# A change to a kernel

A Trainium2 kernel in Tile for eight cores. Each change is traced through the code before it is run; then its result is given, and at the end why.

## The inputs

From the reference program:

~~~python
kernel_name = 'mk_prb_d1_jaxref_r4_b132f3'
~~~

The reference program's inputs, by name, type and shape, before any split over the cores:

~~~text
L0_attn_x: bfloat16 [4, 2048, 256]
L0_attn_Wq: bfloat16 [256, 1024]
L0_attn_bq: bfloat16 [1024]
L0_attn_Wk: bfloat16 [256, 1024]
L0_attn_bk: bfloat16 [1024]
L0_attn_Wv: bfloat16 [256, 1024]
L0_attn_bv: bfloat16 [1024]
L0_attn_Wo: bfloat16 [1024, 256]
L0_attn_bo: bfloat16 [256]
L0_ffn_Wq: bfloat16 [256, 256]
L0_ffn_routers: bfloat16 [255, 256]
L0_ffn_leaf_keys: bfloat16 [256, 256]
L0_ffn_leaf_values: bfloat16 [256, 256]
L0_ffn_Wout_w: bfloat16 [256, 256]
L0_ffn_Wout_b: bfloat16 [256]
~~~

## The kernel

This version passes the check below.

~~~python
import concourse.bass as bass
import concourse.tile as tile
from concourse import mybir
from concourse.libnrt import get_dma_mask_from_physical, logical_to_physical_core_id
BF = mybir.dt.bfloat16
F32 = mybir.dt.float32
ACTF = mybir.ActivationFunctionType
ALU = mybir.AluOpType
EPS_LN = 1e-5
EPS_DEN = 1e-6
E1 = 2.718281828459045
NCH = 8
NARM = 128
GROUPS = [(0, 2), (2, 4), (4, 5), (5, 6), (6, 7), (7, 8)]
def input_shard_spec():
    return {"L0_attn_x": (("core_a", "core_b"), "hbm", None)}
def _peer(arm, rank):
    base = arm.logical - arm.logical % 8
    phys = logical_to_physical_core_id(base + rank, arm.node_id_4)
    return phys % 8, arm.pa.rid, get_dma_mask_from_physical(int(arm) % 128, phys)
def kernel(tc, ins, outs):
    nc = tc.nc
    x = ins["L0_attn_x"]
    out = outs[0]
    outv = out.rearrange("b (h c p) f -> (b h) p c f", h=2, c=NCH, p=128)
    row = lambda b: b.rearrange("(o n) -> o n", o=1)
    with (
        tc.sbuf_pool(name="sb", bufs=1) as sb,
        tc.sbuf_pool(name="wk", bufs=3) as wk,
        tc.manual_schedule(),
    ):
        X = sb.tile([128, NCH, 256], BF, name="X")
        xv = x.rearrange("b (c p) f -> p (b c) f", p=128)
        W = {n: sb.tile([128, 2, 1024], BF, name="W" + n) for n in "kvq"}
        R = {n: sb.tile([128, 1024], BF, name="R" + n) for n in "kv"}
        R["q"] = R["k"]
        brow = {n: sb.tile([1, 1024], BF, name="brow" + n) for n in "kv"}
        brow["q"] = brow["k"]
        Wo = sb.tile([128, 8, 256], BF, name="Wo")
        FWq = sb.tile([128, 2, 256], BF, name="FWq")
        RT_n = sb.tile([128, 2, 256], BF, name="RT_n")
        LV = sb.tile([128, 2, 256], BF, name="LV")
        WO2 = sb.tile([128, 2, 256], BF, name="WO2")
        b1 = sb.tile([128, 256], BF, name="b1")
        b2 = sb.tile([128, 256], BF, name="b2")
        ident = sb.tile([128, 128], BF, name="ident")
        mask = sb.tile([128, 2, 4, 128], BF, name="mask")
        neg1 = sb.tile([128, 1], F32, name="neg1")
        epsln = sb.tile([128, 1], F32, name="epsln")
        junk = sb.tile([128, 1], F32, name="junk")
        Rst = sb.tile([128, 8, 65], BF, name="Rst")
        XN = sb.tile([128, NCH, 256], BF, name="XN")
        Vx = sb.tile([128, NCH, 16, 65], BF, name="Vx")
        nc.sync.dma_start(out=X[:, 0:2, :], in_=xv[:, 0:2, :])
        nc.scalar.dma_start(out=X[:, 2:4, :], in_=xv[:, 2:4, :])
        nc.sync.dma_start(out=X[:, 4:6, :], in_=xv[:, 4:6, :])
        nc.scalar.dma_start(out=X[:, 6:8, :], in_=xv[:, 6:8, :])
        nc.vector.memset(neg1[:], -1.0)
        nc.vector.memset(epsln[:], EPS_LN / (E1 * E1))
        nc.vector.memset(XN[:, :, 0:1], 1.0)
        nc.vector.memset(RT_n[:, 1, :], 0.0)
        nc.scalar.activation(out=junk[:], in_=epsln[:], func=ACTF.Sqrt, bias=epsln[:])
        nc.gpsimd.memset(ident[:], 1.0)
        nc.gpsimd.affine_select(out=ident[:], in_=ident[:], pattern=[[1, 128]], compare_op=ALU.is_equal,
                                fill=0.0, base=0, channel_multiplier=-1)
        kv = lambda w: w.rearrange("(k p) n -> p k n", p=128)
        def load_w(n, eng):
            w, b = ins["L0_attn_W" + n], ins["L0_attn_b" + n]
            eng.dma_start(out=W[n][:], in_=kv(w))
            eng.dma_start(out=R[n][:], in_=w[0:1, :].to_broadcast([128, 1024]))
            eng.dma_start(out=brow[n][:], in_=row(b))
        wkd = ins["L0_attn_Wk"]
        for h in range(2):
            hs = slice(h * 512, (h + 1) * 512)
            nc.sync.dma_start(out=W["k"][:, :, hs], in_=kv(wkd)[:, :, hs])
            nc.sync.dma_start(out=R["k"][:, hs], in_=wkd[0:1, hs].to_broadcast([128, 512]))
            if h == 0:
                nc.sync.dma_start(out=brow["k"][:], in_=row(ins["L0_attn_bk"]))
        rt = ins["L0_ffn_routers"]
        nc.gpsimd.dma_start(out=RT_n[:, 0, :], in_=rt[0:128, :])
        nc.gpsimd.dma_start(out=RT_n[0:127, 1, :], in_=rt[128:255, :])
        nc.gpsimd.dma_start(out=LV[:], in_=kv(ins["L0_ffn_leaf_values"]))
        nc.gpsimd.dma_start(out=WO2[:], in_=kv(ins["L0_ffn_Wout_w"]))
        nc.gpsimd.dma_start(out=FWq[:], in_=kv(ins["L0_ffn_Wq"]))
        nc.gpsimd.memset(Rst[:], 0.0)
        nc.gpsimd.memset(Vx[:, :, :, 64:65], 1.0)
        load_w("v", nc.sync)
        nc.sync.dma_start(out=b1[:], in_=row(ins["L0_attn_bo"]).to_broadcast([128, 256]))
        nc.sync.dma_start(out=b2[:], in_=row(ins["L0_ffn_Wout_b"]).to_broadcast([128, 256]))
        nc.sync.dma_start(out=Wo[:], in_=ins["L0_attn_Wo"].rearrange("(t p) n -> p t n", p=128))
        land = [sb.tile([128, 8, b - a, 256], BF, name=f"land{g}") for g, (a, b) in enumerate(GROUPS)]
        with tc.collective(replica_groups=[list(range(8))],
                           shared_outs=[Rst[:]] + [l[:] for l in land], sems=1 + len(GROUPS)) as cc:
            p8_cm = tc.psum_pool(name="p8", bufs=4)
            p8 = p8_cm.__enter__()
            tick = [0]
            def bank(shape, dt, name, tag=None):
                if tag is None:
                    tag = "an"[tick[0] % 2]
                    tick[0] += 1
                return p8.tile(shape, dt, name=name, tag=tag)
            xnT = sb.tile([128, 2, 1024], BF, name="xnT")
            st6 = sb.tile([128, NCH, 6], F32, name="st6")
            mv = sb.tile([128, NCH, 2], F32, name="mv")
            rs = sb.tile([128, NCH], F32, name="rs")
            def warm(n):
                pw = bank([128, 512], F32, "warm")
                for i in range(n):
                    nc.tensor.matmul(pw[:, 0:128], lhsT=ident[:], rhs=ident[:], start=True, stop=True)
            def ln_a(h):
                cr = range(4 * h, 4 * h + 4)
                for c in cr:
                    nc.vector.bn_stats(out=st6[:, c, :], in_=X[:, c, :])
                    if c % 4:
                        nc.vector.bn_aggr(out=mv[:, c - 1, :], in_=st6[:, c - 1, :])
                nc.vector.bn_aggr(out=mv[:, 4 * h + 3, :], in_=st6[:, 4 * h + 3, :])
                nc.scalar.activation(out=rs[:, 4 * h:4 * h + 4], in_=mv[:, 4 * h:4 * h + 4, 1], func=ACTF.Sqrt,
                                     bias=epsln[:], scale=1.0 / (E1 * E1))
            def ln_b(h):
                h0 = 4 * h
                nc.vector.reciprocal(rs[:, h0:h0 + 4], rs[:, h0:h0 + 4])
                for c in range(h0, h0 + 4):
                    nc.vector.tensor_scalar(out=XN[:, c, 1:256], in0=X[:, c, 1:256], scalar1=mv[:, c, 0:1],
                                            scalar2=rs[:, c:c + 1], op0=ALU.subtract, op1=ALU.mult)
            def ln_c(q):
                ptx = bank([128, 2, 2, 128], BF, "ptx")
                for ci in range(2):
                    for k in range(2):
                        nc.tensor.transpose(ptx[:, k, ci, :], XN[:, 2 * q + ci, k * 128:(k + 1) * 128], ident[:])
                dst = xnT[:, :, q * 256:(q + 1) * 256]
                src = ptx[:].rearrange("p k c t -> p k (c t)")
                if q >= 2:
                    nc.vector.tensor_copy(dst, src)
                else:
                    nc.scalar.copy(dst, src)
                if q == 1:
                    nc.scalar.activation(out=junk[:], in_=neg1[:], func=ACTF.Exp, bias=neg1[:])
            ff = {}
            G = sb.tile([128, 2, 256], BF, name="G")
            P = sb.tile([128, 2, 256], BF, name="P")
            def transpose_w(src):
                p = bank([128, 2, 2, 128], BF, "pw")
                for k in range(2):
                    for m in range(2):
                        nc.tensor.transpose(p[:, k, m, :], src[:, m, k * 128:(k + 1) * 128], ident[:])
                return p
            def evac_w(p, name):
                d = sb.tile([128, 2, 256], BF, name=name)
                nc.scalar.copy(d[:], p[:].rearrange("p k m n -> p k (m n)"))
                return d
            def prep_w(n, eng, h0=0, h1=1024):
                w = h1 - h0
                eng.tensor_tensor(out=W[n][:, :, h0:h1], in0=W[n][:, :, h0:h1],
                                  in1=R[n][:, h0:h1].unsqueeze(1).to_broadcast([128, 2, w]), op=ALU.subtract)
                eng.tensor_scalar(
                    out=W[n][0:1, 0, h0:h1], in0=brow[n][:, h0:h1], scalar1=0.0 if n == "v" else 1.0, scalar2=E1,
                    op0=ALU.add, op1=ALU.mult)
            fq = sb.tile([128, 2, 256], BF, name="fq")
            f0 = sb.tile([128, 2], F32, name="f0")
            warm(36)
            wtr = [transpose_w(RT_n), transpose_w(LV)]
            warm(8)
            ln_a(0)
            ln_a(1)
            ln_b(0)
            ln_b(1)
            for q in range(4):
                ln_c(q)
                if q == 1:
                    wtr.append(transpose_w(WO2))
            prep_w("k", nc.gpsimd, 0, 256)
            prep_w("k", nc.gpsimd, 256, 512)
            prep_w("k", nc.gpsimd, 512, 1024)
            load_w("q", nc.sync)
            nc.vector.tensor_copy(f0[:], FWq[:, :, 0])
            for k in range(2):
                nc.vector.tensor_scalar(out=fq[:, k, :], in0=FWq[:, k, :], scalar1=f0[:, k:k + 1], scalar2=None,
                                        op0=ALU.subtract)
            prep_w("v", nc.gpsimd)
            prep_w("q", nc.gpsimd)
            bs = sb.tile([128, 256], F32, name="bs")
            nc.gpsimd.tensor_tensor(out=bs[:], in0=b1[:], in1=b2[:], op=ALU.add)
            nc.gpsimd.tensor_scalar_mul(bs[:], bs[:], 1.0 / 128)
            nc.gpsimd.memset(mask[:], 1.0)
            nc.gpsimd.affine_select(out=mask[:], in_=mask[:], pattern=[[0, 2], [0, 4], [1, 128]], compare_op=ALU.is_ge,
                                    fill=0.0, base=0, channel_multiplier=-1)
            cs = lambda c: slice(c * 128, (c + 1) * 128)
            KT = sb.tile([128, 8, 1024], BF, name="KT")
            QT = sb.tile([128, 8, 1024], BF, name="QT")
            def proj(w, dst, t):
                for half in range(2):
                    hs = slice(half * 512, (half + 1) * 512)
                    ps = bank([128, 512], F32, "psj")
                    for k in range(2):
                        nc.tensor.matmul(ps[:], lhsT=w[:, k, t * 128:(t + 1) * 128], rhs=xnT[:, k, hs],
                                         start=(k == 0), stop=(k == 1))
                    e = wk.tile([128, 512], BF, name="e")
                    nc.scalar.activation(out=e[:], in_=ps[:], func=ACTF.Exp, scale=1.0 / E1)
                    nc.vector.scalar_tensor_tensor(out=dst[:, t, hs], in0=e[:], scalar=E1, in1=ps[:],
                                                   op0=ALU.min, op1=ALU.max)
            def ffn_g2():
                pg = bank([128, 2, 256], F32, "pg")
                for cb in range(2):
                    for k in range(2):
                        nc.tensor.matmul(pg[:, cb, :], lhsT=fq[:, k, cb * 128:(cb + 1) * 128], rhs=ff["rtT"][:, k, :],
                                         start=(k == 0), stop=(k == 1))
                nc.vector.tensor_copy(G[:], pg[:])
            lvs = sb.tile([128, 2, 2, 128], BF, name="lvs")
            def ffn_p1():
                pair = ff["lvT"][:].rearrange("p k (n two) -> p k n two", two=2)
                nc.gpsimd.tensor_tensor(out=lvs[:, :, 0, :], in0=pair[:, :, :, 1], in1=pair[:, :, :, 0], op=ALU.add)
                nc.gpsimd.tensor_tensor(out=lvs[:, :, 1, :], in0=pair[:, :, :, 1], in1=pair[:, :, :, 0], op=ALU.subtract)
            def ffn_p2():
                pp = bank([128, 2, 256], F32, "pp")
                for mb in range(2):
                    for k in range(2):
                        nc.tensor.matmul(pp[:, mb, :], lhsT=lvs[:, k, mb, :], rhs=ff["woT"][:, k, :],
                                         start=(k == 0), stop=(k == 1))
                nc.vector.scalar_tensor_tensor(out=P[:, 0, :], in0=pp[:, 0, :], scalar=1.0 / 256, in1=bs[:],
                                               op0=ALU.mult, op1=ALU.add)
                nc.vector.tensor_scalar_mul(P[:, 1, :], pp[:, 1, :], 1.0 / 256)
            T = sb.tile([128, NCH, 128], F32, name="T")
            t7T = sb.tile([128, 1024], BF, name="t7T")
            def gates(h):
                pz = bank([128, 4, 128], F32, "pz")
                for ci in range(4):
                    c = 4 * h + ci
                    for k in range(2):
                        nc.tensor.matmul(pz[:, ci, 0:127], lhsT=xnT[:, k, cs(c)], rhs=G[:, k, 0:127],
                                         start=(k == 0), stop=(k == 1))
                nc.scalar.activation(out=T[:, 4 * h:4 * h + 4, 0:127], in_=pz[:, :, 0:127], func=ACTF.Tanh,
                                     scale=0.5 / E1)
            def gates7(h):
                hs = slice(h * 512, (h + 1) * 512)
                pz = bank([128, 512], F32, "pz7")
                for k in range(2):
                    nc.tensor.matmul(pz[:], lhsT=G[:, k, 127:255], rhs=xnT[:, k, hs], start=(k == 0), stop=(k == 1))
                nc.scalar.activation(out=t7T[:, hs], in_=pz[:], func=ACTF.Tanh, scale=0.5 / E1)
            lp = [sb.tile([128, NCH, 1 << l], BF, name=f"lp{l}") for l in range(8)]
            nc.gpsimd.memset(lp[0][:], 1.0)
            tm = sb.tile([128, NCH, 64], F32, name="tm")
            def tree(l):
                n = 1 << l
                nv = lp[l + 1][:].rearrange("p c (n two) -> p c n two", two=2)
                tl = T[:, :, n - 1:2 * n - 1]
                m = tm[:, :, 0:n]
                nc.gpsimd.tensor_tensor(out=m, in0=tl, in1=lp[l][:], op=ALU.mult)
                nc.gpsimd.tensor_tensor(out=nv[:, :, :, 1], in0=lp[l][:], in1=m, op=ALU.add)
                nc.gpsimd.tensor_tensor(out=nv[:, :, :, 0], in0=lp[l][:], in1=m, op=ALU.subtract)
            lpT = sb.tile([128, 2, 1024], BF, name="lpT")
            def lptr(h):
                hs = slice(h * 512, (h + 1) * 512)
                pl = bank([128, 4, 128], BF, "pl")
                for ci in range(4):
                    nc.tensor.transpose(pl[:, ci, :], lp[7][:, 4 * h + ci, :], ident[:])
                nc.scalar.copy(lpT[:, 0, hs], pl[:].rearrange("p c t -> p (c t)"))
                nc.gpsimd.tensor_tensor(out=lpT[:, 1, hs], in0=t7T[:, hs], in1=lpT[:, 0, hs], op=ALU.mult)
            Sb = sb.tile([128, NCH, 8, 65], BF, name="Sb")
            Sf = [sb.tile([128, 8, 65], F32, name=f"Sf{i}") for i in range(5)]
            KTOK = {}
            def ktr(c):
                ptk = bank([128, 8, 128], BF, "ptk")
                for t in range(8):
                    nc.tensor.transpose(ptk[:, t, :], KT[:, t, cs(c)], ident[:])
                kt = wk.tile([128, 8, 128], BF, name="kt")
                if c in (0, 7):
                    nc.vector.tensor_copy(kt[:], ptk[:])
                else:
                    nc.scalar.copy(kt[:], ptk[:])
                KTOK[c] = kt
            def vproj(c):
                for half in range(2):
                    ps = bank([128, 512], F32, "psv")
                    for k in range(2):
                        nc.tensor.matmul(ps[:], lhsT=xnT[:, k, cs(c)], rhs=W["v"][:, k, half * 512:(half + 1) * 512],
                                         start=(k == 0), stop=(k == 1))
                    vsrc, vdst = ps[:].rearrange("p (h e) -> p h e", e=64), Vx[:, c, 8 * half:8 * half + 8, 0:64]
                    if c in (2, 4, 6):
                        nc.vector.tensor_scalar_mul(vdst, vsrc, 1.0 / E1)
                    else:
                        nc.scalar.mul(vdst, vsrc, 1.0 / E1)
            def state(c):
                kt = KTOK.pop(c)
                for a in range(2):
                    asl = slice(4 * a, 4 * a + 4)
                    ps = bank([128, 4, 65], F32, "pst")
                    for p in range(4):
                        t = 4 * a + p
                        for par in range(2):
                            nc.tensor.matmul(ps[par * 64:(par + 1) * 64, p, :],
                                             lhsT=kt[:, t, par * 64:(par + 1) * 64],
                                             rhs=Vx[:, c, 2 * t + par, :], start=True, stop=True)
                    cur = Sf[c % 5][:, asl] if c < NCH - 1 else Sb[:, c, asl]
                    if c == 0:
                        nc.vector.tensor_copy(cur, ps[:])
                    else:
                        nc.vector.tensor_tensor(out=cur, in0=ps[:], in1=Sf[(c - 1) % 5][:, asl], op=ALU.add)
                if c < NCH - 2:
                    nc.gpsimd.tensor_copy(Sb[:, c, :, :], Sf[c % 5][:])
            def kp(t):
                proj(W["k"], KT, t)
                if t < 3:
                    n_ = ("rtT", "lvT", "woT")[t]
                    ff[n_] = evac_w(wtr[t], n_)
                if t == 4:
                    ffn_g2()
            def tr(*ls):
                for l in ls:
                    tree(l)
            def st2(c):
                state(c)
                state(c + 1)
            def gt(h):
                gates(h)
                gates7(h)
            Q = lambda t: proj(W["q"], QT, t)
            for t in range(7):
                kp(t)
            V, T_ = vproj, ktr
            SP = sb.tile([128, NCH, 8, 65], BF, name="SP")
            def mk_sp(c):
                if c:
                    (nc.vector if c < 3 else nc.gpsimd).tensor_tensor(out=SP[:, c], in0=Sb[:, c - 1], in1=Rst[:], op=ALU.add)
            UL = [(0, 0), (1, 0), (0, 1), (1, 1)] + [(c, g) for c in range(2, NCH) for g in range(2)]
            F = sb.tile([128, NCH, 256], BF, name="F")
            AM, ON, OT, PF = {}, {}, {}, {}
            def scores(u):
                c, g = UL[u]
                pa = [bank([128, 4, 128], F32, "pa", "a") for _ in range(2)]
                for p in range(4):
                    t = 4 * g + p
                    for par in range(2):
                        rows = slice(par * 64, par * 64 + 64)
                        nc.tensor.matmul(pa[par][:, p, :], lhsT=KT[rows, t, cs(c)], rhs=QT[rows, t, cs(c)],
                                         start=True, stop=True)
                am = wk.tile([128, 2, 4, 128], BF, name="am", bufs=4)
                dv = u == 1 or (3 < u < 14 and u % 2 == 0)
                if dv:
                    nc.vector.tensor_tensor(out=am[:, 0], in0=pa[0][:], in1=mask[:, 0], op=ALU.mult)
                for par in range(1 if dv else 0, 2):
                    nc.scalar.copy(am[:, par], pa[par][:])
                    nc.gpsimd.affine_select(out=am[:, par], in_=am[:, par], pattern=[[0, 4], [1, 128]],
                                            compare_op=ALU.is_ge, fill=0.0, base=0, channel_multiplier=-1)
                AM[u] = am
            V(0); kp(7); V(1); V(2); T_(0); gt(0); Q(0); gt(1); ffn_p1(); tr(0, 1, 2, 3, 4, 5, 6); Q(1)
            T_(1); Q(2); st2(0); ffn_p2(); Q(3); T_(2); V(3); Q(4); T_(3); V(4); st2(2); T_(4); V(5); T_(5); Q(5); lptr(0); st2(4); Q(6); lptr(1)
            V(6); T_(6); V(7); T_(7); scores(0); st2(6)
            for arm in tc.SwitchCoreId([mybir.EngineType.Pool], n=NARM):
                r = arm.logical % 8
                if r % 2 == 0:
                    pid, rid, m = _peer(arm, r + 1)
                    cc.remote_dma(Rst[:], Sb[:, NCH - 1, :, :], remote_sem=cc.sems[0], pid=pid,
                                  routing_id=rid, dma_engine_mask=m)
                else:
                    src = logical_to_physical_core_id(arm.logical - 1, arm.node_id_4)
                    m = get_dma_mask_from_physical(src, int(arm) % 128)
                    cc.wait_inc(cc.sems[0], bin(m).count("1"), acquire=[Rst[:]])
            def inter(u, v=None):
                c, g = UL[u]
                first = v is None
                if first:
                    v = [bank([128, 4, 65], F32, "pn", "n") for _ in range(2)]
                for p in range(4):
                    t = 4 * g + p
                    for par in range(2):
                        rows = slice(par * 64, par * 64 + 64)
                        nc.tensor.matmul(v[par][:, p, :], lhsT=QT[rows, t, cs(c)],
                                         rhs=(SP[rows, c, t, :] if c else Rst[rows, t, :]),
                                         start=first and p == 0, stop=not first and p == 3)
                return v
            def intra(u, v=None):
                c, g = UL[u]
                am = AM.pop(u)
                first = v is None
                if first:
                    v = [bank([128, 4, 65], F32, "pn", "n") for _ in range(2)]
                for par in range(2):
                    for p in range(4):
                        t = 4 * g + p
                        nc.tensor.matmul(v[par][:, p, :], lhsT=am[:, par, p, :], rhs=Vx[:, c, 2 * t + par, :],
                                         start=first and p == 0, stop=not first and p == 3)
                return v
            def norm(us, vs):
                rden = wk.tile([128, 2, 2, 4], F32, name="rden")
                n = len(us)
                for i, (u, v) in enumerate(zip(us, vs)):
                    c, g = UL[u]
                    if g == 0:
                        ON[c] = wk.tile([128, 16, 64], BF, name="On")
                    for par in range(2):
                        nc.vector.tensor_scalar_add(rden[:, i, par], v[par][:, :, 64], EPS_DEN * E1 * E1)
                nc.vector.reciprocal(rden[:, 0:n], rden[:, 0:n])
                for i, (u, v) in enumerate(zip(us, vs)):
                    c, g = UL[u]
                    onv = ON[c][:, 8 * g:8 * g + 8, :].rearrange("p (b a) e -> p a b e", a=2)
                    for par in range(2):
                        nc.vector.tensor_tensor(out=onv[:, par], in0=v[par][:, :, 0:64],
                                                in1=rden[:, i, par].unsqueeze(2).to_broadcast([128, 4, 64]), op=ALU.mult)
            def otr(u):
                c, g = UL[u]
                po = bank([128, 4, 128], BF, "po", "a")
                Of = ON[c][:].rearrange("p (t a) e -> p t (a e)", a=2)
                for p in range(4):
                    nc.tensor.transpose(po[:, p, :], Of[:, 4 * g + p, :], ident[:])
                ot = wk.tile([128, 4, 128], BF, name="ot", bufs=5)
                if u % 2 == 0 or u == 2 * NCH - 1:
                    nc.vector.tensor_copy(ot[:], po[:])
                else:
                    nc.scalar.copy(ot[:], po[:])
                OT[(c, g)] = ot
            def outproj(c, last=False):
                pf = bank([128, 256], F32, "pf", "a")
                for k in range(2):
                    nc.tensor.matmul(pf[:], lhsT=lpT[:, k, cs(c)], rhs=P[:, k, :], start=(k == 0), stop=False)
                for g in range(2):
                    if last and g == 0:
                        otr(NU - 1)
                    ot = OT.pop((c, g))
                    for p in range(4):
                        nc.tensor.matmul(pf[:], lhsT=ot[:, p, :], rhs=Wo[:, 4 * g + p, :], start=False,
                                         stop=(g == 1 and p == 3))
                nc.vector.tensor_tensor(out=F[:, c, :], in0=pf[:], in1=X[:, c, :], op=ALU.add)
                send(c)
            def send(c):
                for g, (a, b) in enumerate(GROUPS):
                    if b != c + 1:
                        continue
                    for arm in tc.SwitchCoreId([mybir.EngineType.Pool, mybir.EngineType.SP], n=NARM):
                        r = arm.logical % 8
                        if r:
                            pid, rid, m = _peer(arm, 0)
                            cc.remote_dma(land[g][:, r, :, :], F[:, a:b, :], remote_sem=cc.sems[1 + g],
                                          pid=pid, routing_id=rid, dma_engine_mask=m)
                        else:
                            tot = 0
                            for s in range(1, 8):
                                sp = logical_to_physical_core_id(arm.logical + s, arm.node_id_4)
                                tot += bin(get_dma_mask_from_physical(sp, int(arm) % 128)).count("1")
                            nc.sync.dma_start(out=outv[0, :, a:b, :], in_=F[:, a:b, :])
                            cc.wait_inc(cc.sems[1 + g], tot, acquire=[land[g][:]])
                            for d in range(a, b):
                                nc.sync.dma_start(out=outv[1:8, :, d, :].rearrange("s p f -> p s f"),
                                                  in_=land[g][:, 1:8, d - a, :])
            nc.gpsimd.tensor_copy(Sb[:, NCH - 2, :, :], Sf[(NCH - 2) % 5][:])
            Q(7)
            NU = 2 * NCH
            scores(1)
            mk_sp(1)
            v0 = intra(0)
            scores(2)
            inter(0, v0)
            norm([0], [v0])
            v1 = intra(1)
            inter(1, v1)
            norm([1], [v1])
            scores(3)
            mk_sp(2)
            scores(4)
            va = inter(2)
            otr(0)
            intra(2, va)
            norm([2], [va])
            vb = inter(3)
            scores(5)
            otr(1)
            intra(3, vb)
            norm([3], [vb])
            for k in range(2, NCH):
                ua, ub = 2 * k, 2 * k + 1
                if ub + 1 < NU:
                    scores(ub + 1)
                va = inter(ua)
                vb = inter(ub)
                if k + 1 < NCH:
                    mk_sp(k + 1)
                if ub + 2 < NU:
                    scores(ub + 2)
                otr(ua - 2)
                intra(ua, va)
                if k == NCH - 1:
                    norm([ua], [va])
                intra(ub, vb)
                if k == NCH - 1:
                    norm([ub], [vb])
                else:
                    norm([ua, ub], [va, vb])
                otr(ub - 2)
                if k == 2:
                    outproj(0)
                outproj(k - 1)
            otr(NU - 2)
            outproj(NCH - 1, last=True)
            p8_cm.__exit__(None, None, None)
~~~

## The check

Each version is built for the chip and then run in the instruction-level simulator with its race detector on. The run must end, and the outputs must be finite and agree with the reference within bounds. A version can fail by a data race, a semaphore race, a deadlock, NaN or inf, wrong values, a read of memory that it has not written, or a refusal by the build. The simulator fills memory that was never written with NaN and refuses most reads of bytes that still belong to an earlier tile. Tile gives a tile its slot at its first write; tiles of one tag take their slots in the order in which the code first writes them, while other ready work may be reordered; a deadlock over slots is found when the kernel is built.

## Change 1, to the kernel above

~~~diff
--- before.py
+++ after.py
@@ -91,14 +91,15 @@
         land = [sb.tile([128, 8, b - a, 256], BF, name=f"land{g}") for g, (a, b) in enumerate(GROUPS)]
         with tc.collective(replica_groups=[list(range(8))],
                            shared_outs=[Rst[:]] + [l[:] for l in land], sems=1 + len(GROUPS)) as cc:
-            p8_cm = tc.psum_pool(name="p8", bufs=4)
+            p8_cm = tc.psum_pool(name="p8", bufs=1)
             p8 = p8_cm.__enter__()
-            tick = [0]
-            def bank(shape, dt, name, tag=None):
-                if tag is None:
-                    tag = "an"[tick[0] % 2]
-                    tick[0] += 1
-                return p8.tile(shape, dt, name=name, tag=tag)
+            turn = {None: 0, "a": 0, "n": 0}
+            base = {None: (0, 8), "a": (0, 4), "n": (4, 4)}
+            def bank(shape, dt, name, grp=None):
+                lo, n = base[grp]
+                i = lo + turn[grp] % n
+                turn[grp] += 1
+                return p8.tile(shape, dt, name=name, tag=f"b{i}")
             xnT = sb.tile([128, 2, 1024], BF, name="xnT")
             st6 = sb.tile([128, NCH, 6], F32, name="st6")
             mv = sb.tile([128, NCH, 2], F32, name="mv")
~~~

### Trace

1. The diff has one hunk, inside `tc.collective`.
   - `p8_cm = tc.psum_pool(name="p8", bufs=4)` becomes `bufs=1`.
   - `tick` goes. `turn` and `base` come in, with three independent counters.
   - `bank` now forms the tag `f"b{i}"`. Unnamed calls turn over b0..b7, `"a"` over b0..b3, `"n"` over b4..b7.
   - No semaphore, shape, operand or SBUF tile changes.

2. Space. Before, there were tags `"a"` and `"n"` with four slots each, 8 banks in all. Now there are tags b0..b7 with one slot each. The largest tiles are `[128, 512]` F32, `[128, 4, 128]` F32 and `[128, 2, 256]` F32, 2048 bytes per partition, and `[128, 8, 128]` BF, 2048 bytes. Each fits one 2 KiB bank, and 8 x 2 KiB is the 16 KiB of a partition. The Trainium skill, "PSUM — Partial Sum Buffer", gives 8 banks per partition. The space holds exactly.

3. Call forms. `bank([128, 4, 128], F32, "pa", "a")` passes the group as the fourth positional argument, which is now `grp`. No call uses the keyword `tag=` on `bank`. `base[None]`, `base["a"]` and `base["n"]` all exist. `turn` is a dict mutated in place, so no name becomes local by accident.

4. What the tags change in meaning. Under four slots a new tile of a tag could take any of the four that was free. Under one slot the new tile must have the slot of its direct predecessor of that tag, so every accessor of that predecessor must be finished. The question for each tile is whether its last read stands, in code order, before the first write of the next tile with its number.

5. First trips of the unnamed counter, by hand.
   - `warm(36)`: 0, b0.
   - `transpose_w(RT_n)`: 1, b1.
   - `transpose_w(LV)`: 2, b2.
   - `warm(8)`: 3, b3.
   - `ln_c(0)`: 4, b4.
   - `ln_c(1)`: 5, b5.
   - `transpose_w(WO2)`: 6, b6.
   - `ln_c(2)`: 7, b7.
   - `ln_c(3)`: 8, b0, after the warm tile, which has no reader.
   - `kp(0)`: `psj` 9, b1 and `psj` 10, b2.
   - `kp(1)`: 11, b3 and 12, b4.
   - `kp(2)`: 13, b5 and 14, b6.

6. Who holds b1 at allocation 9? `wtr[0]` is read only by `ff[n_] = evac_w(wtr[t], n_)`, and in `kp` this line stands after `proj(W["k"], KT, t)`. So the first matmul into the `psj` of `kp(0)`, half 0, needs b1 while its reader `nc.scalar.copy(d[:], p[:]...)` is still to come. Allocation 10 wants b2, where `wtr[1]` waits for the end of `kp(1)`. Allocation 14 wants b6, where `wtr[2]` waits for the end of `kp(2)`. All three long-lived tiles are met by a successor before their read.

7. Did four slots per tag meet the same thing? In the passing code, ticks 1, 3, 5, 7, 9 were `"n"`: `wtr[0]`, warm, `ln_c(1)`, `ln_c(2)`, `psj`. At the fifth, the warm tile and the `ln_c` tiles were already done, so a slot was free without `wtr[0]`. For `"a"`, ticks 0, 2, 4, 6, 8, 10: `wtr[1]` and `wtr[2]` held two slots, and the other two kept turning. The holders cost capacity but blocked nothing. The fixed numbers take that freedom away.

8. Does the blocked matmul close a cycle? The matmul for `psj` in b1 waits for the release of `wtr[0]`, which waits for the ScalarE copy into `rtT`. On ScalarE, `proj` writes `nc.scalar.activation(out=e[:], in_=ps[:], func=ACTF.Exp, ...)` for half 0 and half 1 before that copy. The Exp of half 0 reads the blocked `ps`. The skill page on PSUM states that the ScalarE queue is strict FIFO, so if the code order is kept the copy stands behind an Exp that cannot start. The chain is matmul, release, copy, Exp, matmul: a closed ring.

9. Could the copy be moved ahead of the Exp? By data it is ready: `wtr[0]` is complete and `rtT` is a fresh SBUF tile. If ready work were taken past the blocked `proj`, the copy would free b1 and the ring would open; the same holds for b2 and b6. Against this stands `tc.manual_schedule()` in the `with` header, which points to the written order being kept on each engine. The printed lines do not show what it permits, so the deadlock is likely rather than proven.

10. The rest of the unnamed tiles. `psv`, `pst`, `pg`, `pp`, `pz`, `pz7`, `pl`, `ptk` and `ptx` are each consumed in the function that makes them, before the next `bank` call of the same number. No second holder appears.

11. The `"a"` group. `scores` takes two tiles and reads them into `am` at once. `otr` takes one and copies it. `outproj` holds `pf` while, for `last`, `otr(NU - 1)` takes one more: consecutive numbers out of four, so distinct banks. Closed.

12. The `"n"` group. `v0` takes b4, b5; `v1` takes b6, b7; `va` takes b4, b5 after `norm([0], [v0])`; `vb` takes b6, b7 after `norm([1], [v1])`. In the loop, k = 2 through 7, `va` and `vb` fill b4..b7 and are normed before the next trip. `start=first and p == 0` clears one bank per tile, and each tile has its own bank. Closed.

13. Mixing of groups: b0..b3 serve both unnamed and `"a"` tiles. `scores(0)` takes b0, b1 before `st2(6)` and `Q(7)`; its reads precede them, and one tag's order is still tracked by Tile. No race arises.

14. Weighing. The only defect found is the early return of b1, b2 and b6 to `psj` tiles while the transposed weights wait there. With the written order kept on ScalarE the build meets a slot cycle in `kp(0)`. If ready work may pass, the version runs through with correct values. The forecast is a deadlock found at build, with real doubt because of step 9.

Verdict before the run: it deadlocks (chance of passing: 38 in 100).

### Result

The version deadlocked.

~~~text
concourse.bass_interp.DeadlockException: Deadlock detected!
Tile psj_331 (needed by I-332, InstMatmult from kernel.py::196) is waiting for a slot of tag 'b1' of pool 'p8' (bufs=1); all of that tag's slots are held by pw_211.
If the tiles on a line above must be live at the same time, raise bufs= for their tag or give some of them another tag.
Core 0, ins I-333, InstMatmult from kernel.py::196 deadlocked waiting for instruction I-332, InstMatmult from kernel.py::196 to start in instruction I-333
Core 0, ins I-335, InstActivation from kernel.py::199 deadlocked waiting for instruction I-333, InstMatmult from kernel.py::196 to complete in instruction I-335
Core 0, ins I-336, InstTensorScalarPtr from kernel.py::200 deadlocked waiting for instruction I-335, InstActivation from kernel.py::199 to complete in instruction I-336
Core 0, ins I-338, InstMatmult from kernel.py::196 deadlocked waiting for instruction I-333, InstMatmult from kernel.py::196 to start in instruction I-338
Core 0, ins I-341, InstActivation from kernel.py::199 deadlocked waiting for instruction I-339, InstMatmult from kernel.py::196 to complete in instruction I-341
Core 0, ins I-341, InstActivation from kernel.py::199 deadlocked waiting for instruction I-335, InstActivation from kernel.py::199 to start in instruction I-341
Core 0, ins I-342, InstTensorScalarPtr from kernel.py::200 deadlocked waiting for instruction I-341, InstActivation from kernel.py::199 to complete in instruction I-342
Core 0, ins I-342, InstTensorScalarPtr from kernel.py::200 deadlocked waiting for instruction I-336, InstTensorScalarPtr from kernel.py::200 to start in instruction I-342
Core 0, ins I-344, InstTensorCopy from kernel.py::150 deadlocked waiting for instruction I-34
~~~

## Trying a fix

Steps 6 and 8 found this. `psj_331` is allocation 9, `pw_211` is `wtr[0]`, I-332 is the blocked matmul and I-335 its Exp; cut line I-344, line 150, is the `evac_w` copy. All three copies must precede the first `proj`, freeing b1, b2 and b6.

~~~diff
--- before.py
+++ after.py
@@ -300,8 +300,8 @@
                     nc.gpsimd.tensor_copy(Sb[:, c, :, :], Sf[c % 5][:])
             def kp(t):
+                if t == 0:
+                    for i, n_ in enumerate(("rtT", "lvT", "woT")):
+                        ff[n_] = evac_w(wtr[i], n_)
                 proj(W["k"], KT, t)
-                if t < 3:
-                    n_ = ("rtT", "lvT", "woT")[t]
-                    ff[n_] = evac_w(wtr[t], n_)
                 if t == 4:
                     ffn_g2()
~~~

The three ScalarE copies depend only on transposes written before `kp(0)`, so b1, b2 and b6 are released before allocations 9, 10 and 14 need them. No tile is added, so the PSUM count stays at eight banks. A recount of the later unnamed, "a" and "n" tiles finds every last read before its successor's first write. The remaining risk is a hidden ordering fault in the late phase; it looks small. Chance of passing: 92 in 100.

The patched version passed the check.

The run confirms that the three early copies end the deadlock for the check; the patched version was not run on a chip. It cures the fault and keeps the eight one-slot tags, but puts all three copies before every projection Exp. "All three copies must precede the first `proj`" is too strong: `wtr[2]` need only be read before allocation 14, in `kp(2)`. Copying after each `transpose_w` is another place, not tested.

## Why change 1 failed

A tag with `bufs=1` passes its slot to the next tile only after the last use of the present one. Tile's slot rule and the written order on each engine therefore decide the case: a read that stands on its own engine behind work that needs the slot cannot free it. Before the change, four slots per tag let the weight tiles stay while other slots turned over, so no `psj` had to take a bank that was still unread.

On a chip. The build stops while the instructions are being ordered, so no program exists and nothing reaches a chip.

The trace in hindsight. The forecast was right, and by the real cause. Steps 5, 6 and 8 decided it and hold. Step 9 left open that the copy might pass the blocked Exp; the result settles that it did not: the cut last line lists the copy I-344 itself as deadlocked, and I-341 waits for I-335 to start, which is ScalarE in written order. The build stopped at b1, so the later waits on b2 and b6 were not seen on their own. The patched version passed with all three weight tiles read early, and the run does not show which of the later two copies had to move. Steps 10 to 13 found no further holder, and the pass agrees with them. Step 7's account of the passing kernel holds as well.

To carry over. When a pool's shared slots are replaced by fixed one-slot tags handed out in rotation, number the tiles in order and check that no long-lived tile's last use waits, by data or by its engine's written order, for work that needs the next tile of that tag. Writing the last use before the rotation returns to the tag is a simple way to ensure this.
